# A change to a kernel

A Trainium2 kernel in raw Bass. Each change is traced through the code before it is run; then its result is given, and at the end why.

## The inputs

From the reference program:

~~~python
kernel_name = 'mk_xattn_ffn_d2_seqx_r4_5405a5'
~~~

The reference program's inputs, by name, type and shape:

~~~text
x: float32 [16, 100, 512]
ctx_512: float32 [16, 361, 128]
L0_xattn_Wq: float32 [2048, 512]
L0_xattn_w_kc_q: float32 [16, 128, 384]
L0_xattn_w_kc_kv: float32 [16, 128, 128]
L0_xattn_W_qr: float32 [16, 384, 64]
L0_xattn_W_kr: float32 [16, 128, 64]
L0_xattn_Wo: float32 [512, 2048]
L0_ffn_w_gate_up: float32 [4096, 512]
L0_ffn_w_proj: float32 [512, 2048]
L1_xattn_Wq: float32 [512, 512]
L1_xattn_Wkv_expand: float32 [1024, 128]
L1_xattn_Wout: float32 [512, 512]
L1_ffn_gate_weight: float32 [32, 512]
L1_ffn_gate_up_proj: float32 [32, 384, 512]
L1_ffn_down_proj: float32 [32, 512, 192]
L1_ffn_layer_alpha: float32 []
~~~

## The kernel

This version passes the check below. Parts that the changes do not touch are left out, as marked.

~~~python
from contextlib import ExitStack
import numpy as np
import concourse.bass as bass
from concourse import mybir
ALU = mybir.AluOpType
ACT = mybir.ActivationFunctionType
AX = mybir.AxisListType.X
F32 = mybir.dt.float32
F16 = mybir.dt.float16
BF16 = mybir.dt.bfloat16
P = 128
BATCH, SEQ, DIM = 16, 100, 512
TOK = BATCH * SEQ
KT = DIM // P
CB = 4
CH = CB * SEQ
NCH = BATCH // CB
KEYS, DC = 361, 128
KEYT = [128, 128, KEYS - 256]
HEADS, HK, DCQ, RD = 16, 128, 384, 64
GROUPS = HEADS // 4
# ... lines 22 to 33 left out
    def __init__(self, core, name, per=1, depth=0):
        self.sem, self.per, self.depth = core.sem(name), per, depth
    def start(self, engine):
        engine.sem_inc(self.sem, self.per * self.depth)
    def after(self, n, part=None):
        return n * self.per + self.depth * self.per + (self.per if part is None else part)
# ... lines 40 to 42 left out
    def __init__(self, core, name, slots, per, depth=0):
# ... lines 44 to 53 left out
    def sem(self, name):
        handle = self.sems.enter_context(self.nc.semaphore(name))
        if self.sems is not self.whole:
            self.early.append(handle)
        return handle
# ... lines 59 to 100 left out
class LayerNorm:
    def __init__(self, core, ctx, tag, group, banks=2):
        self.core, self.group, self.tag = core, group, tag
# ... lines 104 to 117 left out
    def moments(self, dve, b, j):
        row = self.core.x_rows[:, bass.ds(b, 1), :].rearrange("p b f -> p (b f)")
        self.core.nc.vector.bn_stats(self.st[:, bass.ds(j, 1), :].rearrange("p j f -> p (j f)"), row
                                     ).then_inc(self.stat.sem, 1)
# ... lines 122 to 137 left out
    def before_root(self, dve, g):
        nc, st = self.core.nc, self.st[:, 0:self.group, :]
        mean_sum, diff, m2, mean, d2, var = (self.t[:, k, 0:self.group] for k in range(6))
        done = self.counted(dve, g, [0])
        dve.wait_ge(self.stat.sem, self.stat.after(g))
        done(nc.vector.tensor_tensor(mean_sum, st[:, :, 1], st[:, :, 4], ALU.add))
        done(nc.vector.tensor_tensor(diff, st[:, :, 1], st[:, :, 4], ALU.subtract))
        done(nc.vector.tensor_tensor(m2, st[:, :, 2], st[:, :, 5], ALU.add))
        done(nc.vector.tensor_scalar(mean, mean_sum, 0.5, None, ALU.mult))
        done(nc.vector.tensor_tensor(d2, diff, diff, ALU.mult))
        done(nc.vector.scalar_tensor_tensor(var, d2, DIM / 4.0, m2, ALU.mult, ALU.add))
        done(nc.vector.tensor_scalar(var, var, 1.0 / DIM, LN_EPS, ALU.mult, ALU.add))
    def after_root(self, dve, g):
        nc = self.core.nc
        var, std, r0, q, rstd = (self.t[:, k, 0:self.group] for k in range(5, 10))
        done = self.counted(dve, g, [7])
        dve.wait_ge(self.rooted.sem, self.rooted.after(g))
        done(nc.vector.reciprocal(r0, std))
        done(nc.vector.tensor_tensor(q, r0, r0, ALU.mult))
        done(nc.vector.tensor_tensor(q, q, var, ALU.mult))
        done(nc.vector.tensor_scalar(q, q, -0.5, 1.5, ALU.mult, ALU.add))
        done(nc.vector.tensor_tensor(rstd, r0, q, ALU.mult))
    def root(self, act, g):
        act.wait_ge(self.small.sem, self.small.after(g, 7))
        self.core.nc.scalar.activation(self.t[:, 6, 0:self.group], self.t[:, 5, 0:self.group], ACT.Sqrt).then_inc(self.rooted.sem, 1)
# ... lines 163 to 176 left out
    def high(self, act, b, p, use=None):
        act.wait_ge(self.turned.sem, self.turned.after(b if use is None else use))
        self.core.nc.scalar.activation(self.cols(self.core.hT_hi, b), self.sums(p), ACT.Copy).then_inc(self.hi.sem, 1)
# ... lines 180 to 193 left out
def prepare(core, w):
    nc = core.nc
    core.gate = (w["gateT"], w["alpha"])
# ... lines 197 to 211 left out
    with ExitStack() as ctx:
# ... lines 213 to 222 left out
        kcq, wqr, wq, kckv, wo = (head[:, :, a:z] for a, z in zip(ends, ends[1:]))
        g = core.sb(ctx, "g", [P, 2, RD], F32)
        kr = core.sb(ctx, "kr", [P, HEADS // 2, DC], F32)
        ln = LayerNorm(core, ctx, "ln0", CB)
# ... lines 227 to 237 left out
        with nc.Block() as block:
            @block.sync
            def _(sp):
# ... lines 241 to 280 left out
            def _(pool):
# ... lines 282 to 285 left out
                half = DC // 2
# ... lines 287 to 306 left out
            def _(pe):
# ... lines 308 to 349 left out
            def _(act):
# ... lines 351 to 355 left out
                def context_hi(i, b, p):
                    act.wait_ge(saved[p].sem, saved[p].room(i))
                    act.wait_ge(roped.sem, roped.after(b))
                    nc.scalar.activation(parts[:, p, 0], r[:, p], ACT.Copy).then_inc(hi.sem, 1)
                    act.wait_ge(turned.sem, turned.after(b))
                    nc.scalar.activation(lat_parts[:, p, 0, :], lat_cols(p), ACT.Copy).then_inc(hi.sem, 1)
                    nc.scalar.activation(parts[:, p, 2], key_cols(p), ACT.Copy).then_inc(hi.sem, 1)
                def inner_hi(h, p):
# ... lines 364 to 366 left out
                    nc.scalar.activation(g[:, p, :], g_sums(p), ACT.Copy).then_inc(g_copied.sem, 1)
# ... lines 368 to 393 left out
            def _(dve):
# ... lines 395 to 422 left out
                for n in range(BATCH):
                    c, bi, p = n // CB, n % CB, n % 2
# ... lines 425 to 454 left out
        self.nc, self.core, D = core.nc, core, self.D
# ... lines 456 to 510 left out
def attention0(core, w_ternary, ln_next):
# ... lines 512 to 531 left out
    with ExitStack() as ctx:
# ... lines 533 to 545 left out
        tb = core.banks(ctx, "t_bank", 2)
# ... lines 547 to 570 left out
        with nc.Block() as block:
            @block.sync
            def _(sp):
# ... lines 574 to 597 left out
            def _(pe):
# ... lines 599 to 629 left out
                def scores(c, s, e):
                    bi, g = divmod(s, GROUPS)
                    if e == 0:
                        pe.wait_ge(kv_in[bi % 2].sem, kv_in[bi % 2].after(c * (CB // 2) + bi // 2))
# ... lines 634 to 661 left out
                def values(c, s):
                    bi = s // GROUPS
# ... lines 664 to 766 left out
            def _(act):
# ... lines 768 to 794 left out
                def context_hi(c, s):
                    bi, g = divmod(s, GROUPS)
# ... lines 797 to 799 left out
                def copy_out(c, m):
                    act.wait_ge(o_sum.sem, o_sum.after(c * KT + m))
                    nc.scalar.activation(oT[:, m % 2, :], ob[m % 2][:, 0:CH], ACT.Copy).then_inc(o_copied.sem, 1)
# ... lines 803 to 853 left out
            def _(pool):
# ... lines 855 to 863 left out
            def _(dve):
# ... lines 865 to 884 left out
                def invert(c, s):
                    dve.wait_ge(powered.sem, powered.after(c * 2 * STEPS + 2 * s + 1))
                    n = len(tiles_of(s % GROUPS))
                    nc.vector.reciprocal(small[:, s % 3, 2, 0:n], small[:, s % 3, 1, 0:n]).then_inc(inverse.sem, 1)
# ... lines 889 to 893 left out
                def context_lo(c, s):
                    bi, g = divmod(s, GROUPS)
# ... lines 896 to 898 left out
                def add_rows(c, m):
                    dve.wait_ge(o_turned.sem, o_turned.after(c * KT + m))
                    rows = x[:, c * CB:(c + 1) * CB, m * P:(m + 1) * P]
                    nc.vector.scalar_tensor_tensor(rows, rows_bank(m)[0:SEQ, :].rearrange("p (b f) -> p b f", b=CB),
                                                   1.0 / N_SCALE, rows, ALU.mult, ALU.add).then_inc(rows_added.sem, 1)
# ... lines 904 to 906 left out
                def moments(c, bi):
                    dve.wait_ge(rows_added.sem, rows_added.after(c * KT + KT - 1))
                    ln_next.moments(dve, c * CB + bi, c * CB + bi)
# ... lines 910 to 914 left out
                for c in range(NCH):
                    more, older = c < LAST, c >= 1
                    for s in range(STEPS + 3):
# ... lines 918 to 946 left out
                        if older and 5 <= s < 5 + CB:
                            moments(c - 1, s - 5)
# ... lines 949 to 958 left out
                    else:
# ... lines 960 to 964 left out
                        for bi in range(CB):
                            moments(c, bi)
    core.others()
SPLIT_COLS = 768
SPLIT_PARTS = 6
SPLITS = PAIRS * SPLIT_PARTS // NCH
class ExpertSplit:
    D = 4
    def __init__(self, core, ctx):
        self.core, self.nc, D = core, core.nc, self.D
# ... lines 975 to 997 left out
    def areas(self, j, h):
# ... lines 999 to 1003 left out
        half = SPLIT_COLS // 2
        o = o[:, h * SPLIT_COLS:(h + 1) * SPLIT_COLS]
        return tuple((f[:, a:a + half], o[:, a:a + half]) for a in (0, half))
    def hi(self, act, c, j):
# ... lines 1008 to 1010 left out
        for f, o in self.areas(j, 0):
            self.nc.scalar.activation(o, f, ACT.Copy, scale=W2).then_inc(self.hi_done.sem, 1)
    def lo(self, dve, c, j):
        dve.wait_ge(self.hi_done.sem, self.hi_done.after(c * SPLITS + j))
        for (f, o), (_, hi) in zip(self.areas(j, 1), self.areas(j, 0)):
# ... lines 1016 to 1024 left out
def norm_and_load(core, ln):
    core.first_norm = ln
    core.up_parts = [core.up_in] + [core.sem(f"up_weights_in{g}") for g in range(1, HT // 4)]
    with ExitStack() as ctx:
        ln.take_buffers(ctx, 2)
        with core.nc.Block() as block:
            @block.sync
            def _(sp):
# ... lines 1033 to 1039 left out
            def _(dve):
# ... lines 1041 to 1044 left out
            def _(pe):
# ... lines 1046 to 1049 left out
            def _(act):
                ln.root(act, 0)
# ... lines 1052 to 1058 left out
def ffn0(core, t):
# ... lines 1060 to 1069 left out
    core.split_gu = nc.dram_tensor("split_gu", [PAIRS, P, KT, 2 * 2 * 2 * INTER], F16, kind="Internal").ap()
    core.split_d = nc.dram_tensor("split_d", [PAIRS, P, 2, 3 * DIM], F16, kind="Internal").ap()
    with ExitStack() as ctx:
# ... lines 1073 to 1080 left out
        ln = LayerNorm(core, ctx, "ln2", CB, banks=1)
# ... lines 1082 to 1092 left out
        with nc.Block() as block:
            @block.sync
            def _(sp):
                w_f = core.w1_f
# ... lines 1097 to 1102 left out
                for n in range(NCH * SPLITS):
# ... lines 1104 to 1106 left out
                    if n == SPLITS:
                        sp.dma_start(w_f[:, 0:KT, :], t["W1qT"].rearrange("(k p) n -> p k n", p=P)
                                     ).then_inc(core.w1_in, 16)
                        sp.dma_start(w_f[:, 2 * KT:2 * KT + 2, :], t["W1kvT"].rearrange("p (k n) -> p k n", k=2)
                                     ).then_inc(core.w1_in, 16)
                    if n == SPLITS + 4:
                        sp.dma_start(w_f[:, KT:2 * KT, :], t["W1oT"].rearrange("(k p) n -> p k n", p=P)
# ... lines 1114 to 1117 left out
            def _(pe):
# ... lines 1119 to 1132 left out
                def squares(c):
                    pe.wait_ge(summed.sem, summed.after(c * HT + HT - 1))
                    pe.wait_ge(added.sem, added.after(c * KT - 1))
                    for bi in range(CB):
                        last = nc.tensor.matmul(r_ps[0][0:SEQ, bi:bi + 1], tot[:, bi * SEQ:(bi + 1) * SEQ],
# ... lines 1138 to 1150 left out
                def rows(c, m):
# ... lines 1152 to 1155 left out
                    for bi in range(CB):
                        last = nc.tensor.transpose(r_ps[0][0:SEQ, bi * P:(bi + 1) * P],
                                                   dT[:, m % 2, bi * SEQ:(bi + 1) * SEQ], core.ident[:, :])
                    last.then_inc(d_turned.sem, 1)
                def chunk(c, before):
                    for t in range(HT):
                        up(c, t)
                        if before and t == 0:
                            rows(c - 1, KT - 1)
# ... lines 1165 to 1169 left out
                    for m in range(KT):
# ... lines 1171 to 1175 left out
                        else:
                            rows(c, m - 1)
# ... lines 1178 to 1180 left out
                rows(NCH - 1, KT - 1)
            @block.scalar
            def _(act):
# ... lines 1184 to 1191 left out
                def high(c, t):
                    act.wait_ge(made.sem, made.after(c * HT + t))
                    nc.scalar.activation(hh[:, 0, t, :], hf[:, t % 2, :], ACT.Copy).then_inc(act_hi.sem, 1)
# ... lines 1195 to 1202 left out
                def chunk(c, before):
                    for t in range(HT + 1):
# ... lines 1205 to 1209 left out
                        if before and t == 4:
                            ln.root(act, c - 1)
# ... lines 1212 to 1219 left out
                    for m in range(KT):
                        act.wait_ge(d_sum.sem, d_sum.after(c * KT + m))
                        nc.scalar.activation(dT[:, m % 2, :], d_ps[m % 2][:, 0:CH], ACT.Copy).then_inc(d_copied.sem, 1)
# ... lines 1223 to 1232 left out
            def _(dve):
# ... lines 1234 to 1260 left out
                def inverse(c):
# ... lines 1262 to 1266 left out
                    v, root, y, z = (r[:, j, :] for j in range(4))
# ... lines 1268 to 1272 left out
                    done(nc.vector.reciprocal(y, root))
# ... lines 1274 to 1277 left out
                def add_rows(c, m):
                    dve.wait_ge(d_turned.sem, d_turned.after(c * KT + m))
                    for bi in range(CB):
                        rows = x[:, bass.ds(c * CB + bi, 1), m * P:(m + 1) * P].rearrange("p b f -> p (b f)")
                        nc.vector.scalar_tensor_tensor(rows, r_ps[0][0:SEQ, bi * P:(bi + 1) * P],
                                                       r[:, 2, bi:bi + 1], rows, ALU.mult, ALU.add
# ... lines 1284 to 1289 left out
                def chunk(c, before):
                    for t in range(HT + 1):
# ... lines 1292 to 1303 left out
                        if before and t in (1, 2):
                            if t == 1:
                                dve.wait_ge(added.sem, added.after(c * KT - 1))
                            for b in (2 * t - 2, 2 * t - 1):
                                ln.moments(dve, (c - 1) * CB + b, b)
                        if before and t == 3:
                            ln.before_root(dve, c - 1)
                        if before and t == 5:
                            ln.after_root(dve, c - 1)
# ... lines 1313 to 1336 left out
class Banks:
    def __init__(self, core, ctx, name, n, order):
        self.ps = core.banks(ctx, name, n)
        self.free = [core.sem(f"{name}{k}_free") for k in range(n)]
        self.place = {use: divmod(k, n) for k, use in enumerate(order)}
        assert len(self.place) == len(order)
    def bank(self, use):
        return self.ps[self.place[use][1]]
    def sem(self, use):
        return self.free[self.place[use][1]]
    def before(self, use):
        return self.place[use][0]
    def after(self, use):
        return self.place[use][0] + 1
W1_Q, W1_KV, W1_O = 16.0, 64.0, 64.0
K_UP = 16.0
QK = 2 * KT
HQ = HEADS // KT
LAG = 2
LAST = BATCH + LAG + 4
NORM2_FROM = 2
# ... lines 1358 to 1370 stand in the diff
    return NORMS.get(s, ())
def bank_uses():
    order = [("qk", 0, j) for j in range(QK)] + [("v", 0)]
    for s in range(LAST):
        b, c, i = s - LAG, s // CB + 1, s % CB
        old = 0 <= b < BATCH
        if old:
            order += [("turn", b, j) for j in range(HQ)]
        if s + 1 < BATCH:
            order += [("v", s + 1)]
        if c < NCH:
            order += [("qk", c, i)]
        if s < BATCH:
# ... lines 1384 to 1392 stand in the diff
        order += [("rows", k, m) for k, m in outs_at(s)]
    return order
def attention1(core, ln_all):
    nc = core.nc
    x = core.x_rows
    gate, alpha_in = core.gate
    core.mask = core.hT_lo[0:SEQ, 0, 0:BATCH * NEXP].rearrange("p (b e) -> p b e", e=NEXP)
    w_in, w_hi, w_lo = core.w1_in, core.sem("w1_hi"), core.sem("w1_lo")
    w_f, lat = core.w1_f, core.lat
    j_sum, j_hi = Steps(core, "proj_sum"), Steps(core, "proj_hi")
    scored, peak, parted = Steps(core, "scored1"), Steps(core, "peak1"), Steps(core, "peak1_parts", per=2)
    tops_turned, shifted, powered = Steps(core, "peak1_turned"), Steps(core, "shifted1", per=HQ), Steps(core, "exp1", per=HQ)
# ... lines 1405 to 1407 left out
    turned, p_hi = Steps(core, "turned1", per=HQ), Steps(core, "p1_hi", per=HQ)
# ... lines 1409 to 1416 left out
    core.xtab = nc.dram_tensor("xtab", [TOK, XCOLS], F32, kind="Internal").ap()
    core.acc = [nc.dram_tensor(f"acc{k}", [TOK, DIM], F32, kind="Internal").ap() for k in range(NACC)]
    def job_qk(c, j):
        return QK + 1 + (c - 1) * (QK + CB) + (j % KT) * 3 + (2 if j >= KT else 1) if c else j
    def job_v(b):
        if b == 0:
            return QK
        c, i = divmod(b - 1, CB)
        return QK + 1 + c * (QK + CB) + (i * 3 if c < NCH - 1 else i)
    with ExitStack() as ctx:
        wq = core.sb(ctx, "w1_q", [P, 2, KT, DIM], F16)
        wo = core.sb(ctx, "w1_o", [P, 2, KT, DIM], F16)
# ... lines 1429 to 1438 left out
        select = core.sb(ctx, "head_select", [TOPS, HQ, KT, SEQ], BF16)
# ... lines 1440 to 1454 left out
        core.gate_parts = pg, comb, t8, kept8, over_total, factor
# ... lines 1456 to 1460 left out
        h = w_f[0:SEQ, 0:HB, :]
        ln = LayerNorm(core, ctx, "ln3c", CB, banks=0)
        ln.h, ln.turned.depth = h, HB
        ln2 = ln_all
        ln2.regroup(CB)
        sbank = ctx.enter_context(nc.psum_tensor("s1_banks", [P, HQ, 512], F32))
        tb = Banks(core, ctx, "t1_bank", 4, bank_uses())
# ... lines 1468 to 1475 left out
        def group(ap, j):
            return ap.rearrange("p (m j) k -> p j m k", j=HQ)[:, j]
        with nc.Block() as block:
            @block.sync
            def _(sp):
# ... lines 1481 to 1488 left out
                for k in range(NCH):
                    for m in range(KT):
                        sp.wait_ge(tb.sem(("rows", k, m)), tb.after(("rows", k, m)))
# ... lines 1492 to 1502 left out
            def _(pe):
# ... lines 1504 to 1511 left out
                def project_qk(c, j):
                    bank = take(("qk", c, j))
                    if (c, j) == (NCH - 1, 0):
                        for b in range(BATCH - CB, BATCH):
                            pe.wait_ge(tb.sem(("ln2", b)), tb.after(("ln2", b)))
                    m, s = slice((j % KT) * P, (j % KT + 1) * P), slice(c * CH, (c + 1) * CH)
                    if j < KT:
                        terms = [(wq[:, w, k, m], a[:, k, s]) for k in range(KT)
                                 for w, a in ((0, core.hT_hi), (0, core.hT_lo), (1, core.hT_hi))]
                    else:
                        terms = [(wkv[:, w, 0, m], lat[:, a, s]) for w, a in ((0, 0), (0, 1), (1, 0))]
                    sum_up(bank[:, 0:CH], terms).then_inc(j_sum.sem, 1)
                def project_v(b):
                    bank = take(("v", b))
                    s = slice(b * SEQ, (b + 1) * SEQ)
                    terms = [(lat[:, a, s], wkv[:, w, 1, :]) for w, a in ((0, 0), (0, 1), (1, 0))]
                    sum_up(bank[0:SEQ, :], terms).then_inc(j_sum.sem, 1)
                def scores(b):
                    c, s = b // CB, slice(b % CB * SEQ, (b % CB + 1) * SEQ)
                    if b % CB == 0:
                        for j in (KT - 1, QK - 1):
                            pe.wait_ge(tb.sem(("qk", c, j)), tb.after(("qk", c, j)))
                    for j in range(HQ):
# ... lines 1535 to 1539 left out
                    for m in range(KT):
                        for i, (a, k) in enumerate(((0, 0), (1, 0), (0, 1))):
                            for j in range(HQ):
                                r = slice(32 * j, 32 * j + 32)
# ... lines 1544 to 1553 left out
                def shift(b):
                    if b == 0:
                        pe.wait_ge(picked, 1 + HQ)
                    pe.wait_ge(tb.sem(("top", b)), tb.after(("top", b)))
                    for j in range(HQ):
# ... lines 1559 to 1561 left out
                def turn(b, j):
# ... lines 1563 to 1565 left out
                    for m in range(KT):
                        last = nc.tensor.transpose(bank[0:SEQ, m * SEQ:(m + 1) * SEQ], pr[:, b % 3, HQ * m + j, :],
                                                   core.ident[0:SEQ, 0:SEQ])
                    last.then_inc(turned.sem, 1)
                def values(b):
                    pb = take(("values", b))
                    pe.wait_ge(tb.sem(("v", b)), tb.after(("v", b)))
                    for j in range(HQ):
                        pe.wait_ge(tb.sem(("turn", b, j)), tb.after(("turn", b, j)))
                    for m in range(KT):
                        for i, (w, a) in enumerate(((0, 0), (0, 1), (1, 0))):
                            for j in range(HQ):
                                n = HQ * m + j
# ... lines 1579 to 1582 left out
                def output(k, m):
                    pe.wait_ge(tb.sem(("values", k * CB + CB - 1)), tb.after(("values", k * CB + CB - 1)))
                    bank = take(("out", k, m))
                    terms = [(wo[:, w, n, m * P:(m + 1) * P], aT[:, k % 2, a, n, :]) for n in range(KT)
                             for w, a in ((0, 0), (0, 1), (1, 0))]
                    sum_up(bank[:, 0:CH], terms).then_inc(o_sum.sem, 1)
                def output_rows(k, m):
                    pe.wait_ge(tb.sem(("out", k, m)), tb.after(("out", k, m)))
                    bank = take(("rows", k, m))
                    for bi in range(CB):
                        last = nc.tensor.transpose(bank[0:SEQ, bi * P:(bi + 1) * P],
                                                   oT[:, m % 2, bi * SEQ:(bi + 1) * SEQ], core.ident[:, :])
# ... lines 1595 to 1602 left out
                def norm2_turn(b):
                    pe.wait_ge(ln2.normed.sem, ln2.normed.after(b - (BATCH - CB)))
                    bank = take(("ln2", b))
# ... lines 1606 to 1608 left out
                    last.then_inc(ln2.turned.sem, 1)
                def logit_sums(c):
                    pe.wait_ge(powered.sem, powered.after(BATCH - 1, 1))
                    for b in range(c * CB, (c + 1) * CB):
                        pe.wait_ge(tb.sem(("ln", b)), tb.after(("ln", b)))
                        s = slice(b * SEQ, (b + 1) * SEQ)
# ... lines 1615 to 1620 left out
                ln2.start_pe(pe)
                for j in range(QK):
                    pe.wait_ge(w_lo, min(j, KT) + 1)
                    project_qk(0, j)
                project_v(0)
                for s in range(LAST):
                    b, c, i = s - LAG, s // CB + 1, s % CB
                    old = 0 <= b < BATCH
                    if old:
                        for j in range(HQ):
# ... lines 1631 to 1633 left out
                    if s in SUMS_AFTER_TURN:
                        pe.wait_ge(g_lo, 1)
                        logit_sums(SUMS_AFTER_TURN[s])
                    if s + 1 < BATCH:
                        project_v(s + 1)
                    if c < NCH:
                        project_qk(c, i)
                    if s < BATCH:
                        turn_tops(s)
                    if old:
# ... lines 1644 to 1653 stand in the diff
                    for n in norms_at(s):
                        norm_turn(n)
                    for k, m in outs_at(s):
                        output_rows(k, m)
                    if s in SUMS_LAST:
                        logit_sums(SUMS_LAST[s])
            @block.scalar
            def _(act):
                act.wait_ge(w_in, 64)
                for m in range(KT):
                    n = slice(m * P, (m + 1) * P)
# ... lines 1665 to 1673 stand in the diff
                    act.wait_ge(j_sum.sem, j_sum.after(job_qk(c, j)))
                    nc.scalar.activation(qk_parts(c, j, 0), tb.bank(("qk", c, j))[:, 0:CH], ACT.Copy, scale=qk_scale(j)
                                         ).then_inc(j_hi.sem, 1)
                def v_high(b):
                    act.wait_ge(j_sum.sem, j_sum.after(job_v(b)))
                    nc.scalar.activation(v[:, b % 4, 0, :], tb.bank(("v", b))[0:SEQ, :], ACT.Copy, scale=K_UP / W1_KV
                                         ).then_inc(j_hi.sem, 1)
                def tops_out(b):
# ... lines 1682 to 1684 left out
                    nc.scalar.activation(topsT[:, b % 2, :], tb.bank(("top", b))[0:TOPS, 0:SEQ // 2].bitcast(BF16), ACT.Copy
                                         ).then_inc(tb.sem(("top", b)), 1)
                def exps(b, j):
                    act.wait_ge(shifted.sem, shifted.after(b, j + 1))
                    nc.scalar.activation(group(pr[:, b % 3], j), sbank[0:SEQ, j, 0:CH].rearrange("p (m k) -> p m k", m=KT),
                                         ACT.Exp, scale=SCORE_SCALE).then_inc(powered.sem, 1)
                def probs_high(b, j):
                    act.wait_ge(turned.sem, turned.after(b, j + 1))
                    nc.scalar.activation(group(pT[:, 0], j),
                                         tb.bank(("turn", b, j))[0:SEQ, 0:CH].rearrange("p (m k) -> p m k", m=KT),
                                         ACT.Copy).then_inc(p_hi.sem, 1)
                def attended_high(b):
                    act.wait_ge(pv.sem, pv.after(b))
                    c, s = b // CB, slice(b % CB * SEQ, (b % CB + 1) * SEQ)
                    nc.scalar.activation(aT[:, c % 2, 0, :, s],
                                         tb.bank(("values", b))[:, 0:CH].rearrange("p (m s) -> p m s", m=KT), ACT.Copy
                                         ).then_inc(a_hi.sem, 1)
                def copy_out(k, m):
# ... lines 1703 to 1705 left out
                    nc.scalar.activation(oT[:, m % 2, :], tb.bank(("out", k, m))[:, 0:CH], ACT.Copy
                                         ).then_inc(tb.sem(("out", k, m)), 1)
                def row_high(b):
# ... lines 1709 to 1711 left out
                    nc.scalar.activation(row[:, b % 2, 0, :], h[:, b % HB, :], ACT.Copy).then_inc(row_hi.sem, 1)
                def norm_high(b):
                    act.wait_ge(ln.turned.sem, ln.turned.after(b))
                    nc.scalar.activation(core.hT_hi[:, :, b * SEQ:(b + 1) * SEQ],
                                         tb.bank(("ln", b))[:, 0:KT * SEQ].rearrange("p (k s) -> p k s", k=KT), ACT.Copy
                                         ).then_inc(ln.hi.sem, 1)
                def norm2_high(b):
                    act.wait_ge(ln2.turned.sem, ln2.turned.after(b - (BATCH - CB)))
                    nc.scalar.activation(core.hT_hi[:, :, b * SEQ:(b + 1) * SEQ],
                                         tb.bank(("ln2", b))[:, 0:KT * SEQ].rearrange("p (k s) -> p k s", k=KT),
# ... lines 1722 to 1730 stand in the diff
                    if old:
                        for j in range(HQ):
                            probs_high(b, j)
                    if s + 1 < BATCH:
                        v_high(s + 1)
                    if s < BATCH:
                        tops_out(s)
                    if c < NCH:
                        qk_high(c, i)
                    if old:
                        attended_high(b)
# ... lines 1742 to 1750 stand in the diff
                    for n in norms_at(s):
                        if n < BATCH - CB:
                            row_high(n)
                        norm_high(n)
                    late_weights(s)
                    if s in ROOTED:
                        ln.root(act, ROOTED[s])
# ... lines 1758 to 1760 left out
                nc.scalar.activation(e8, e8, ACT.Exp, scale=1.0 / W2).then_inc(softened, 1)
                act.wait_ge(chain, 2)
                nc.scalar.activation(pg, pg, ACT.Exp, scale=1.0 / W2)
# ... lines 1764 to 1766 left out
            def _(pool):
# ... lines 1768 to 1771 left out
                for j in range(HQ):
                    nc.gpsimd.tensor_copy(select[:, j], head_of[:, :].rearrange("p (m j) -> p j m", j=HQ)[:, j].unsqueeze(2)
# ... lines 1774 to 1799 left out
            @block.vector
            def _(dve):
                for m in range(KT):
                    n = slice(m * P, (m + 1) * P)
                    dve.wait_ge(w_hi, m + 1)
                    nc.vector.scalar_tensor_tensor(wq[:, 1, :, n], w_f[:, 0:KT, n], W1_Q, wq[:, 0, :, n],
                                                   ALU.mult, ALU.subtract).then_inc(w_lo, 1)
                dve.wait_ge(w_hi, KT + 1)
# ... lines 1808 to 1818 stand in the diff
                def qk_low(c, j):
                    use = ("qk", c, j)
                    dve.wait_ge(j_hi.sem, j_hi.after(job_qk(c, j)))
                    nc.vector.scalar_tensor_tensor(qk_parts(c, j, 1), tb.bank(use)[:, 0:CH], qk_scale(j),
                                                   qk_parts(c, j, 0), ALU.mult, ALU.subtract).then_inc(tb.sem(use), 1)
                def v_low(b):
                    use = ("v", b)
                    dve.wait_ge(j_hi.sem, j_hi.after(job_v(b)))
# ... lines 1827 to 1838 left out
                def invert(b):
                    dve.wait_ge(folded.sem, folded.after(b))
                    nc.vector.tensor_reduce(sm[:, b % 3, 2, :], halves[:, :, 0:SEQ // 4], AX, ALU.add).then_inc(totalled.sem, 1)
                    dve.wait_ge(totalled.sem, totalled.after(b))
                    nc.vector.reciprocal(sm[:, b % 3, 3, :], sm[:, b % 3, 2, :]).then_inc(inverse.sem, 1)
                def probs_low(b, j):
                    use = ("turn", b, j)
                    dve.wait_ge(p_hi.sem, p_hi.after(b, j + 1))
                    nc.vector.tensor_tensor(group(pT[:, 1], j),
                                            tb.bank(use)[0:SEQ, 0:CH].rearrange("p (m k) -> p m k", m=KT),
                                            group(pT[:, 0], j), ALU.subtract).then_inc(tb.sem(use), 1)
                def attended_low(b):
                    use = ("values", b)
                    dve.wait_ge(a_hi.sem, a_hi.after(b))
                    c, s = b // CB, slice(b % CB * SEQ, (b % CB + 1) * SEQ)
                    nc.vector.tensor_tensor(aT[:, c % 2, 1, :, s],
                                            tb.bank(use)[:, 0:CH].rearrange("p (m s) -> p m s", m=KT),
                                            aT[:, c % 2, 0, :, s], ALU.subtract).then_inc(tb.sem(use), 1)
                def add_rows(k, m):
                    use = ("rows", k, m)
                    dve.wait_ge(o_turned.sem, o_turned.after(k * KT + m))
                    rows = x[:, k * CB:(k + 1) * CB, m * P:(m + 1) * P]
                    nc.vector.scalar_tensor_tensor(rows, tb.bank(use)[0:SEQ, :].rearrange("p (b f) -> p b f", b=CB),
                                                   1.0 / (K_UP * W1_O), rows, ALU.mult, ALU.add
# ... lines 1863 to 1867 left out
                def norm_low(b):
                    use, s = ("ln", b), slice(b * SEQ, (b + 1) * SEQ)
# ... lines 1870 to 1873 left out
                def norm2_row(j):
                    if j >= 2:
                        dve.wait_ge(ln2.turned.sem, ln2.turned.room(j))
                    nc.vector.tensor_scalar(h[:, j % 2, :], x[:, BATCH - CB + j, :], ln2.t[:, 3, j:j + 1],
                                            ln2.t[:, 9, j:j + 1], ALU.subtract, ALU.mult).then_inc(ln2.normed.sem, 1)
                def norm2_low(b):
                    use, s = ("ln2", b), slice(b * SEQ, (b + 1) * SEQ)
                    dve.wait_ge(ln2.hi.sem, ln2.hi.after(b - (BATCH - CB)))
# ... lines 1882 to 1896 left out
                def choose():
# ... lines 1898 to 1912 left out
                    tt(eq8, eq8, core.descend[:, NEXP - TOPK:NEXP].unsqueeze(1).to_broadcast([SEQ, BATCH, TOPK]), ALU.mult)
                    done(nc.vector.tensor_reduce(place, eq8, AX, ALU.max))
                    tt(eq8, eq8, eight_of(place), ALU.is_equal)
                    tt(eq8, eq8, eight_of(empty), ALU.mult)
                    done(nc.vector.scalar_tensor_tensor(kept8, sc8, TAU, eq8, ALU.is_ge, ALU.max))
                    ts(k8, kept8, -2.0 * LOWEST, LOWEST, ALU.mult, ALU.add)
                    tt(k8, l8, k8, ALU.min)
                    for b in range(BATCH):
# ... lines 1921 to 1956 stand in the diff
                        norm2_low(BATCH - CB + s - NORM2_FROM)
                    for n in norms_at(s):
# ... lines 1959 to 1972 stand in the diff
GU_COLS = KT * 2 * INTER
RING = 2 * GU_COLS + 5 * DIM
TILES = (TOK * TOPK - NEXP) // P + NEXP
GROUP = 4
TABLE = -(-TILES // GROUP) * GROUP
FAR = 32768.0
ROUND = 1.5 * 2.0 ** 23
NX, NACC, NO = 8, 2, 6
class ExpertWeights:
    def __init__(self, core, ctx):
        self.core, self.nc = core, core.nc
        self.ring = core.sb(ctx, "ring", [P, NB * RING], F16)
        self.w_in = Slots(core, "expert_in", NB, per=96)
    def load(self, sp, e):
        core, q, x, r = self.core, e // 2, e % 2, e % NB * RING
        d, h = r + 2 * GU_COLS, P // 2
        sem = self.w_in[e % NB].sem
        main, tail = core.split_d[q][:, :, x * DIM:(x + 1) * DIM], core.split_d[q][x * h:(x + 1) * h, :, 2 * DIM:3 * DIM]
        def pair(rows, col, n):
            return self.ring[rows, d + col * DIM:d + (col + n) * DIM]
        sp.dma_start(self.ring[:, r:d].rearrange("p (k n) -> p k n", k=KT),
                     core.split_gu[q].rearrange("p k (e n) -> p k e n", e=2)[:, :, x, :]).then_inc(sem, 16)
        sp.dma_start(pair(slice(0, P), 0, 2).rearrange("p (h n) -> p h n", h=2), main).then_inc(sem, 16)
        sp.dma_start(pair(slice(0, h), 2, 2).rearrange("p (h n) -> p h n", h=2), tail).then_inc(sem, 16)
        sp.dma_start(pair(slice(h, P), 2, 1), main[0:h, 0, :]).then_inc(sem, 16)
        sp.dma_start(pair(slice(0, h), 4, 1), main[h:P, 0, :]).then_inc(sem, 16)
        sp.dma_start(pair(slice(h, P), 4, 1), tail[:, 0, :]).then_inc(sem, 16)
def route(core, t, ew, ln):
# ... lines 2001 to 2019 left out
    core.sources = core.sb(core.whole, "slot_sources", [P, TABLE], mybir.dt.int32)
    core.xg = core.sb(core.whole, "xg", [P, NX, XCOLS], F32)
    core.tile_tab = core.sb(core.whole, "tile_tab", [1, TABLE // GROUP, 3, GROUP], mybir.dt.int32)
    core.end_tab = core.sb(core.whole, "end_tab", [1, NEXP], mybir.dt.int32)
    core.ident_h = core.sb(core.whole, "ident_h", [P, P], F16)
    with ExitStack() as ctx:
# ... lines 2026 to 2039 left out
        after = core.sb(ctx, "tile_after", [NEXP, TILES], BF16)
# ... lines 2041 to 2061 left out
        with nc.Block() as block:
            @block.sync
            def _(sp):
# ... lines 2065 to 2070 left out
            def _(pe):
# ... lines 2072 to 2098 left out
            def _(act):
                nc.scalar.activation(core.ident_h[:, :], core.ident[:, :], ACT.Copy)
                nc.scalar.activation(core.xg[:, :, :].rearrange("p n c -> p (n c)"),
                                     core.ones[:, 0:1].to_broadcast([P, NX * XCOLS]), ACT.Copy, scale=0.0)
                for n in range(NB):
                    d = n * RING + 2 * GU_COLS + 3 * DIM
                    nc.scalar.activation(ew.ring[P // 2:P, d:d + DIM], core.ones[P // 2:P, 0:1].to_broadcast([P // 2, DIM]),
                                         ACT.Copy, scale=0.0)
                act.wait_ge(consts, ROUTE_CONSTS)
                for b in range(BATCH):
# ... lines 2109 to 2113 left out
                    nc.scalar.activation(hot_id[:, b % OH], hot_q[:, b % OH].rearrange("p n k -> p k n"), ACT.Copy,
                                         scale=token[:, b:b + 1]).then_inc(tile_id.sem, 1)
            @block.gpsimd
            def _(pool):
# ... lines 2118 to 2145 left out
            def _(dve):
# ... lines 2147 to 2232 left out
def experts(core, t, ew, out):
# ... lines 2234 to 2245 left out
    with ExitStack() as ctx:
# ... lines 2247 to 2252 left out
        rows = core.sb(ctx, "rows2", [P, NO, DIM], F32)
# ... lines 2254 to 2259 left out
        def half(bank, n):
# ... lines 2261 to 2263 left out
        def piece(k):
            return slice(k * FLAT // PARTS, (k + 1) * FLAT // PARTS)
        with nc.Block() as block:
            @block.sync
            def _(sp):
# ... lines 2269 to 2289 left out
            def _(pool):
# ... lines 2291 to 2297 left out
                def scatter(i):
# ... lines 2299 to 2302 left out
                    nc.gpsimd.indirect_dma_start(
                        out=core.acc[i % NACC][:, :],
                        out_offset=bass.IndirectOffsetOnAxis(ap=core.sources[:, i:i + 1], axis=0),
                        in_=rows[:, i % NO, :], in_offset=None, bounds_check=TOK - 1, oob_is_err=False,
# ... lines 2307 to 2314 left out
            def _(pe):
                place = {}
                def turn_x(i):
# ... lines 2318 to 2321 left out
                    for k in range(2 * KT):
                        last = nc.tensor.transpose(half(x_ps[i % 2], 2 * KT)[:, k, :], parts[:, k * P:(k + 1) * P],
# ... lines 2324 to 2328 left out
                def load_place(i):
                    _, regs = nc.values_load_multi_w_load_instructions(
# ... lines 2331 to 2349 left out
                def turn_h(i):
# ... lines 2351 to 2353 left out
                    out_ = half(h_ps[i % 2], 3)
# ... lines 2355 to 2388 left out
            def _(act):
# ... lines 2390 to 2396 left out
                def high(i):
# ... lines 2398 to 2400 left out
                    nc.scalar.activation(hc[:, i % 2, 0, :], hf[:, i % 2, :], ACT.Copy).then_inc(h_hi.sem, 1)
                def copy_h(i):
# ... lines 2403 to 2405 left out
                    nc.scalar.activation(hT[:, i % 2], half(h_ps[i % 2], 3), ACT.Copy).then_inc(h_copied.sem, 1)
                def weigh(i):
                    if i % GROUP == 0:
                        _, regs = nc.values_load_multi_w_load_instructions(
# ... lines 2410 to 2417 left out
                    scale = xg[:, i % NX, bass.ds(col[i], 1)]
# ... lines 2419 to 2429 left out
            def _(dve):
                def copy_x(i):
# ... lines 2432 to 2434 left out
                    nc.vector.tensor_copy(xT[:, i % 2], half(x_ps[i % 2], 2 * KT)).then_inc(x_copied.sem, 1)
# ... lines 2436 to 2466 left out
        core = Core(nc, whole)
        core.kv_parts = nc.dram_tensor("kv_parts", [BATCH, P, 4 * 3 * DC], F16, kind="Internal").ap()
        core.lat_parts = nc.dram_tensor("lat_parts", [P, 2, TOK], F16, kind="Internal").ap()
        core.ternary = nc.dram_tensor("ternary", [P, UNITS, DIM], BF16, kind="Internal").ap()
        core.combine = nc.dram_tensor("combine", [NEXP, TOK], F32, kind="Internal").ap()
        core.x_rows = core.sb(whole, "x_rows", [SEQ, BATCH, DIM], F32)
        core.hT_hi = core.sb(whole, "hT_hi", [P, KT, TOK], F16)
        core.hT_lo = core.sb(whole, "hT_lo", [P, KT, TOK], F16)
        core.ident = core.sb(whole, "ident", [P, P], F32)
        core.ident_b = core.sb(whole, "ident_b", [P, P], BF16)
        core.gsum = core.sb(whole, "gsum", [P, P], BF16)
        core.unseen = core.sb(whole, "unseen", [SEQ, 4, SEQ], BF16)
        core.causal = core.sb(whole, "causal", [SEQ, 4, SEQ], BF16)
        core.ones = core.sb(whole, "ones", [P, 1], F32)
        core.made = core.sem("const_made")
        core.descend = core.sb(whole, "descend", [SEQ, NEXP], F32)
# ... lines 2483 to 2502 left out
        core.accT = core.sb(whole, "accT", [P, KT, TOK], F32)
# ... lines 2504 to 2507 left out
def laid_out(i):
    f = {k: np.asarray(v) for k, v in i.items()}
    def by_partition(v):
        n, rows, m = v.shape
# ... lines 2512 to 2544 left out
~~~

## The check

Each version is built for the chip and then run in the instruction-level simulator with its race detector on. The run must end, and the outputs must be finite and agree with the reference within bounds. A version can fail by a data race, a semaphore race, a deadlock, NaN or inf, wrong values, a read of memory that it has not written, or a refusal by the build. The simulator fills memory that was never written with NaN and refuses most reads of bytes that still belong to an earlier tile.

## Change 1, to the kernel above

~~~diff
--- before.py
+++ after.py
@@ -1358,13 +1358,14 @@
 HB = 4
 LOWEST = -1e38
 TOPS = 2 * HEADS
-OUTS = {6: ((0, 0),), 7: ((0, 1),), 8: ((0, 2),), 9: ((0, 3),), 10: ((1, 0),), 11: ((1, 1),), 12: ((1, 2),), 13: ((1, 3),),
-        14: ((2, 0), (2, 1)), 15: ((2, 2), (2, 3)), 17: ((3, 0), (3, 1)), 18: ((3, 2), (3, 3))}
-MOMENTS = {10: 0, 14: 1, 16: 2, 18: 3}
-ROOTED = {10: 0, 14: 1, 16: 2, 18: 3}
-NORMS = {11: (0,), 12: (1,), 13: (2,), 14: (3,), 15: (4, 5), 16: (6, 7), 17: (8, 9), 18: (10, 11), 19: (12, 13),
-         20: (14, 15)}
-SUMS_AFTER_TURN, SUMS_LAST = {16: 0, 17: 1}, {18: 2, 21: 3}
+OUTS = {5: ((0, 0),), 6: ((0, 1),), 7: ((0, 2),), 8: ((0, 3),), 9: ((1, 0),), 10: ((1, 1),), 11: ((1, 2),), 12: ((1, 3),),
+        13: ((2, 0),), 14: ((2, 1),), 15: ((2, 2), (2, 3)), 17: ((3, 0), (3, 1)), 18: ((3, 2), (3, 3))}
+MOMENTS = {9: 0, 13: 1, 16: 2, 18: 3}
+ROOTED = {10: 0, 13: 1, 16: 2, 18: 3}
+NORMS = {11: (0, 1), 12: (2,), 13: (3,), 14: (4, 5), 15: (6, 7), 17: (8, 9, 10, 11), 19: (12, 13), 20: (14, 15)}
+SUMS_AFTER_TURN, SUMS_LAST = {16: 0}, {18: 1, 19: 2, 21: 3}
+def keys_first(s):
+    return any(m == 0 for _, m in OUTS.get(s, ()))
 def outs_at(s):
     return OUTS.get(s, ())
 def norms_at(s):
@@ -1384,9 +1385,8 @@
             order += [("top", s)]
         if old:
             order += [("values", b)]
-        order += [("out", k, m) for k, m in outs_at(s)]
-        if c < NCH:
-            order += [("qk", c, KT + i)]
+        outs, keys = [("out", k, m) for k, m in outs_at(s)], [("qk", c, KT + i)] if c < NCH else []
+        order += keys + outs if keys_first(s) else outs + keys
         if 0 <= s - NORM2_FROM < CB:
             order += [("ln2", BATCH - CB + s - NORM2_FROM)]
         order += [("ln", n) for n in norms_at(s)]
@@ -1644,10 +1644,12 @@
                         values(b)
                     if s < BATCH:
                         shift(s)
+                    if c < NCH and keys_first(s):
+                        project_qk(c, KT + i)
                     for k, m in outs_at(s):
-                        pe.wait_ge(w_lo, KT + 2)
+                        pe.wait_ge(w_lo, KT + 3)
                         output(k, m)
-                    if c < NCH:
+                    if c < NCH and not keys_first(s):
                         project_qk(c, KT + i)
                     if 0 <= s - NORM2_FROM < CB:
                         norm2_turn(BATCH - CB + s - NORM2_FROM)
@@ -1665,9 +1667,11 @@
                     nc.scalar.activation(wq[:, 0, :, n], w_f[:, 0:KT, n], ACT.Copy, scale=W1_Q).then_inc(w_hi, 1)
                 nc.scalar.activation(wkv[:, 0], w_f[:, 2 * KT:2 * KT + 2, :], ACT.Copy, scale=W1_KV).then_inc(w_hi, 1)
                 def late_weights(s):
-                    if s == 0:
-                        nc.scalar.activation(wo[:, 0], w_f[:, KT:2 * KT, :], ACT.Copy, scale=W1_O).then_inc(w_hi, 1)
-                    if s == 1:
+                    if s in (1, 2):
+                        half = slice((s - 1) * KT // 2, s * KT // 2)
+                        nc.scalar.activation(wo[:, 0, half], w_f[:, KT:2 * KT, :][:, half], ACT.Copy, scale=W1_O
+                                             ).then_inc(w_hi, 1)
+                    if s == 3:
                         act.wait_ge(g_in, 32)
                         nc.scalar.activation(gw[:, 0], gf[:, :, :], ACT.Copy, scale=W2).then_inc(g_hi, 1)
                 def qk_high(c, j):
@@ -1722,9 +1726,8 @@
                                          ACT.Copy).then_inc(ln2.hi.sem, 1)
                 for j in range(QK):
                     qk_high(0, j)
-                    if j == QK - 3:
-                        ln2.root(act, 0)
                 v_high(0)
+                ln2.root(act, 0)
                 for s in range(LAST):
                     b, c, i = s - LAG, s // CB + 1, s % CB
                     old = 0 <= b < BATCH
@@ -1742,9 +1745,11 @@
                     if s < BATCH:
                         for j in range(HQ):
                             exps(s, j)
+                    if c < NCH and keys_first(s):
+                        qk_high(c, KT + i)
                     for k, m in outs_at(s):
                         copy_out(k, m)
-                    if c < NCH:
+                    if c < NCH and not keys_first(s):
                         qk_high(c, KT + i)
                     if 0 <= s - NORM2_FROM < CB:
                         norm2_high(BATCH - CB + s - NORM2_FROM)
@@ -1808,11 +1813,12 @@
                 nc.vector.scalar_tensor_tensor(wkv[:, 1], w_f[:, 2 * KT:2 * KT + 2, :], W1_KV, wkv[:, 0],
                                                ALU.mult, ALU.subtract).then_inc(w_lo, 1)
                 def late_weights(s):
-                    if s == 0:
-                        dve.wait_ge(w_hi, KT + 2)
-                        nc.vector.scalar_tensor_tensor(wo[:, 1], w_f[:, KT:2 * KT, :], W1_O, wo[:, 0],
+                    if s in (2, 3):
+                        half = slice((s - 2) * KT // 2, (s - 1) * KT // 2)
+                        dve.wait_ge(w_hi, KT + s)
+                        nc.vector.scalar_tensor_tensor(wo[:, 1, half], w_f[:, KT:2 * KT, :][:, half], W1_O, wo[:, 0, half],
                                                        ALU.mult, ALU.subtract).then_inc(w_lo, 1)
-                    if s == 1:
+                    if s == 4:
                         dve.wait_ge(g_hi, 1)
                         nc.vector.scalar_tensor_tensor(gw[:, 1], gf[:, :, :], W2, gw[:, 0], ALU.mult, ALU.subtract
                                                        ).then_inc(g_lo, 1)
@@ -1921,36 +1927,48 @@
                         nc.vector.match_replace(cutp[:, b, :], k8[:, b, :], lg[:, b, :], 2.0 * LOWEST).then_inc(cut, 1)
                     dve.wait_ge(cut, BATCH)
                     ts(core.mask, cutp[:, :, :], 1.5 * LOWEST, None, ALU.is_lt)
+                def all_added(k):
+                    for n in range(KT):
+                        dve.wait_ge(tb.sem(("rows", k, n)), tb.after(("rows", k, n)))
                 for j in range(QK):
                     qk_low(0, j)
                     if j < CB:
                         ln2.moments(dve, BATCH - CB + j, j)
-                    if j == CB - 1:
-                        ln2.before_root(dve, 0)
                 v_low(0)
-                ln2.after_root(dve, 0)
+                ln2.before_root(dve, 0)
                 for s in range(LAST):
                     b, c, i = s - LAG, s // CB + 1, s % CB
                     old = 0 <= b < BATCH
                     if old:
-                        for j in range(HQ):
+                        probs_low(b, 0)
+                    if 1 <= s < BATCH + 1:
+                        invert(s - 1)
+                    if old:
+                        for j in range(1, HQ):
                             probs_low(b, j)
                     if s < BATCH:
                         peaks(s)
-                    if 1 <= s < BATCH + 1:
-                        invert(s - 1)
                     if s + 1 < BATCH:
                         v_low(s + 1)
+                    if s == 0:
+                        ln2.after_root(dve, 0)
                     if 0 <= s - NORM2_FROM < CB:
                         norm2_row(s - NORM2_FROM)
+                    if c < NCH:
+                        qk_low(c, i)
+                    if old:
+                        attended_low(b)
                     if s - 1 in ROOTED:
                         ln.after_root(dve, ROOTED[s - 1])
                     for n in norms_at(s) if s < BATCH + LAG + 1 else range(BATCH - CB, BATCH) if s == BATCH + LAG + 1 else ():
                         norm_row(n)
-                    if c < NCH:
-                        qk_low(c, i)
-                    if old:
-                        attended_low(b)
+                    late_weights(s)
+                    if s in MOMENTS and s < BATCH + LAG:
+                        all_added(MOMENTS[s])
+                        for bi in range(CB):
+                            ln.moments(dve, MOMENTS[s] * CB + bi, bi)
+                    if s in ROOTED and s < BATCH + LAG:
+                        ln.before_root(dve, ROOTED[s])
                     if c < NCH:
                         qk_low(c, KT + i)
                     if 0 <= s - NORM2_FROM < CB:
@@ -1959,14 +1977,11 @@
                         norm_low(n)
                     for k, m in outs_at(s):
                         add_rows(k, m)
-                    late_weights(s)
-                    if s in MOMENTS:
-                        k = MOMENTS[s]
-                        for n in range(KT):
-                            dve.wait_ge(tb.sem(("rows", k, n)), tb.after(("rows", k, n)))
+                    if s == BATCH + LAG:
+                        all_added(NCH - 1)
                         for bi in range(CB):
-                            ln.moments(dve, k * CB + bi, bi)
-                        ln.before_root(dve, k)
+                            ln.moments(dve, BATCH - CB + bi, bi)
+                        ln.before_root(dve, NCH - 1)
                 choose()
 SCORE_SCALE = float(HD) ** -0.5 / K_UP
 NB = 4
~~~

### Trace

1. Hunks in order.
 - Tables: `OUTS`, `MOMENTS`, `ROOTED`, `NORMS`, `SUMS_*`, new `keys_first`.
 - `bank_uses`: order of `out` and `("qk", c, KT + i)` in the four `t1_bank` PSUM banks.
 - PE: `project_qk(c, KT + i)` moves before `output` when `keys_first(s)`; `w_lo` wait becomes `KT + 3`.
 - ACT `late_weights`: `wo[:, 0]` in two halves at s=1,2; `gw` at s=3.
 - ACT: `ln2.root` moves after `v_high(0)`.
 - ACT: `qk_high` follows `keys_first`.
 - DVE `late_weights`: halves at s=2,3; `gw` low at s=4.
 - DVE: `ln2.before_root` after `v_low(0)`, `ln2.after_root` into s=0; `invert` after `probs_low(b, 0)`; `norm_row`, `late_weights`, `moments` and `before_root` move within the step.
 - DVE tail: moments of chunk 3 at s=18 stay after `add_rows`.

2. Constants: KT=4, HQ=4, QK=8, LAG=2, LAST=22. c<NCH holds for s<12. `keys_first` is true at s=5, 9, 13, 17; keys exist only at 5 and 9.

3. Is the bank order still the PE issue order? At s=5 the list gives turn×4, v6, qk(2,1), top5, values3, qk(2,5), out(0,0), ln2 15, rows(0,0). PE issues `values(b)`, `shift`, `project_qk(c, KT + i)`, `output`, `norm2_turn`, `output_rows`. They agree. At other steps `outs + keys` matches the `not keys_first(s)` branch. Job numbering stays v, qk, key-qk per step, so `job_qk` is still right. ACT uses the same two branches.

4. Does s=5 hang, now that output(0,0) comes in the very step of values(3)? PE waits `tb.after(("values", 3))`, met by `attended_low(3)` on DVE at s=5. Before it DVE runs `probs_low`, `invert(4)`, `peaks(5)`, `v_low(6)`, `norm2_row(3)` and `qk_low(2,1)`. The printed producers are PE or ACT work placed before `output`. The key job needs v6's bank, freed by `v_low(6)`; out needs qk(2,1)'s; ln2 needs top5's; rows needs values3's. All come free earlier, so nothing closes a cycle. s=9, 13 and 17 (values 7, 11, 15) have the same shape.

5. `aT[:, c % 2]` reuse: chunk 0's last output is at s=8 and chunk 2's first `attended_high` (b=8) at s=10. Chunk 1 ends at s=12; b=12 attends at s=14. `attended_high` waits `pv`, which PE increments after those outputs. The Trainium skill states that matmuls start and complete in program order, so the reads are over.

6. Weight halves. ACT s=1 gives `slice(0, 2)`, s=2 gives `slice(2, 4)`; `w_hi` reaches 6, then 7. DVE s=2 waits KT+2=6 for 0:2, s=3 waits 7 for 2:4. `w_lo` ends at 4+1+2=7=KT+3, exactly the PE wait, first used at s=5. ACT already passed `act.wait_ge(w_in, 64)` before reading `w_f`. ACT's end of s=2 needs `norm2_high(12)`, hence `norm2_row(0)`, which DVE issues at s=2 before its s=3 wait. No cycle. `gw`: ACT at 3, DVE at 4; PE's `g_lo` wait still runs at s=16, before every later `logit_sums`. Operands are the old ones narrowed along a free dimension, so they remain legal.

7. ln2 start. ACT: `v_high(0)`, then root waits for `before_root`'s seven results; DVE: `v_low(0)` then `before_root`, needing only `v_high(0)`. No cycle. `after_root` at s=0 waits for that root.
 Is rstd ordered before `norm2_row(0)` at s=2, which prints no wait for j<2? The Trainium skill warns that a same-engine read after write on Vector is not safe by issue alone. Bank indices: qk(1,0) is 10 and qk(1,1) is 14, the same bank. `qk_low(1,0)` follows `after_root` on DVE and frees the bank; PE then projects (1,1); ACT copies it; DVE waits for that in `qk_low(1,1)` at s=1. That wait stands between `after_root` and `norm2_row(0)`, on a chain begun by a DVE instruction after `after_root`, whose completion order on the queue carries rstd. There are also many instructions between. It closes with that chain.

8. Moments now precede `add_rows` in the step. Chunk 0: last rows added at s=8, moments at 9. Chunk 1: 12, then 13. Chunk 2: 15, then 16. Chunk 3 has rows at 18 and takes the separate `s == BATCH + LAG` branch after `add_rows`. `all_added` waits on all four row semaphores, so the read of `x` is ordered.

9. Roots: `before_root` at 10, 13, 16, 18; `ROOTED` makes ACT take the root at the end of the same steps; `after_root` runs at 11, 14, 17, 19. Norm rows: chunk 0 at 11–13, chunk 1 at 14–15, chunk 2 at 17, chunk 3 at 19. Does `before_root(1)` at s=13 overwrite the mean while norm row 3 still needs it? `norm_row(3)` is issued earlier in s=13, before the `bn_stats` of moments(1); `before_root` first waits on `stat` for those `bn_stats`, and that wait covers the earlier read. The bn statistics `st` were consumed by `before_root(0)` at s=10, before moments(1) at 13.

10. The densest step is s=17: turn A,B,C,D; values A; out B, C; ln8 D; ln9 A; ln10 B; ln11 C; rows(3,0) D; rows(3,1) A. ln8 needs `probs_low(15,3)`; ln9 needs `attended_low(15)`; ln10 and ln11 need the two `copy_out`s; the rows need `norm_low(8)` and `norm_low(9)`. ACT runs both copies before `row_high(8)`; PE runs all four `norm_turn`s before `output_rows`; DVE runs all four `norm_low`s before `add_rows`. Nothing circles.
 `h` has HB=4 slots, so rows 8–11 replace 4–7, turned at s=14 and 15. `row` has two slots, so `row_high(10)` must wait for row 8 to leave. The lines that lower and store it are left out. The printed SP wait on rows(k, m) for chunk 2 is satisfied at s=15, so it does not hold row 8 behind chunk 3 within that iteration.

11. Earlier `invert(s-1)`: it waits `folded`, made from exps(s-1), which ACT issues in step s-1 after tops_out(s-1). No printed line makes that depend on peaks(s). The Pool lines that fold are left out; a dependence there cannot be judged.

12. Logits: sums 0 at 16 (norms done by 13), 1 at 18 (by 15), 2 at 19 (by 17), 3 at 21 (by 20). Chunk order is kept, and `powered.after(BATCH - 1, 1)` still guards the score bank. `hT_hi` columns of chunk 0 are rewritten from s=11, long after their projection at the start; chunk 3's columns are read until s=11 and rewritten at 19 or later.

13. Weighing: no printed wait is short and no cycle appears. The riskiest new access is `norm2_row(0)` reading rstd now that `after_root` sits inside s=0; the wait in `qk_low(1,1)` closes it. What remains open is the left-out row store and Pool order. The forecast is a pass.

Verdict before the run: it passes the check (chance of passing: 82 in 100).

### Result

The version passed the check. It also gave the right result on a Trainium2 chip.

## Why change 1 passed

A near version failed with a data race:

~~~text
RaceCondition: Single-core race (core 0)
READ(x_rows) without proper synchronization with prior op WRITE(x_rows) which is DVE instruction #2080, but this READ is only synchronized with DVE instructions through #2079.
[cut]
~~~

From that version to this one:

~~~diff
--- before.py
+++ after.py
@@ -1928,4 +1928,7 @@
                     dve.wait_ge(cut, BATCH)
                     ts(core.mask, cutp[:, :, :], 1.5 * LOWEST, None, ALU.is_lt)
+                def all_added(k):
+                    for n in range(KT):
+                        dve.wait_ge(tb.sem(("rows", k, n)), tb.after(("rows", k, n)))
                 for j in range(QK):
                     qk_low(0, j)
@@ -1962,4 +1965,5 @@
                     late_weights(s)
                     if s in MOMENTS and s < BATCH + LAG:
+                        all_added(MOMENTS[s])
                         for bi in range(CB):
                             ln.moments(dve, MOMENTS[s] * CB + bi, bi)
@@ -1975,4 +1979,5 @@
                         add_rows(k, m)
                     if s == BATCH + LAG:
+                        all_added(NCH - 1)
                         for bi in range(CB):
                             ln.moments(dve, BATCH - CB + bi, bi)
~~~

The place that could most easily break is `ln.moments`, whose `bn_stats` reads rows of `x_rows` that `add_rows` wrote earlier on the same Vector queue. The change moves the moments of chunks 0 to 2 ahead of `add_rows` within the step, still one step after their own last rows, and splits chunk 3 into `if s == BATCH + LAG`, which comes directly after `add_rows(3, 2)` and `add_rows(3, 3)`. The printed `moments` has no wait of its own.

`all_added` keeps it right: `dve.wait_ge(tb.sem(("rows", k, n)), tb.after(("rows", k, n)))` for all four column blocks. The rule, from the Trainium skill and borne out by the message, is that queue order is not enough for a Vector read after a Vector write; it needs a wait or an explicit drain.

The near version lacks the helper and both calls. Its message names a READ of `x_rows` against DVE instruction #2080, a WRITE, with synchronization only through #2079. That fits the first moments of chunk 3, which come right behind `add_rows(3, 2)` and `add_rows(3, 3)`: the write is likely one of these two. The message does not name the pair, and no run with only one call removed is shown (not run). The kernel before the change was protected by the same loop of waits, written inline before its moments.

The trace in hindsight. The forecast was right. Step 8 decided it: it put chunk 3's moments after `add_rows` and closed the read with `all_added`, the line whose absence raced in the near version. Step 13 ranked `norm2_row(0)` as the riskiest access; the shown failure lay in step 8's access instead. Steps 10 and 11 rested on left-out lines, the row store and the Pool fold, and said so; step 5 used the left-out increment of `pv`. The pass settles those doubts for the simulator, and the chip run gave the right result.

To carry over. When a change moves statistics on Vector next to the Vector instructions that write their input, check for a wait on the writers' semaphores, the last writer's above all, directly before the first read.
